# A change to a kernel

A Trainium2 kernel in Tile. Each change is traced through the code before it is run; then its result is given, and at the end why.

## The reference

~~~python
import numpy as np
import jax
import jax.numpy as jnp
def _softmax(x, axis=-1):
    return jax.nn.softmax(x, axis=axis)
def _gelu(x):
    return jax.nn.gelu(x, approximate=True)
def _silu(x):
    return jax.nn.silu(x)
def _sigmoid(x):
    return jax.nn.sigmoid(x)
def _layernorm(x, axis=-1, eps=1e-05):
    m = jnp.mean(x, axis=axis, keepdims=True)
    v = jnp.var(x, axis=axis, keepdims=True)
    return (x - m) / jnp.sqrt(v + eps)
def _scatter_add(tgt, idx, src, axis=0):
    return tgt.at[idx].add(src)
def _segment_sum(src, seg, n):
    return jax.ops.segment_sum(src, seg, n)
kernel_name = 'mk_gnn_preln_d1_gnn_r8_ce48a6'
def setup_inputs(seed: int=0):
    np.random.seed(seed)
    _w = jnp.asarray
    def _rec_inputs():
        import jax
        import jax.numpy as jnp
        _gk = jax.random.key(seed)
        x = -0.000202 + 1 * jax.random.normal(jax.random.fold_in(_gk, 1), (12500, 128), jnp.float32)
        src = jax.random.randint(jax.random.fold_in(_gk, 2), (400000,), 0, 12500, jnp.int32)
        dst = jax.random.randint(jax.random.fold_in(_gk, 3), (400000,), 0, 12500, jnp.int32)
        _o = jnp.argsort(dst, stable=True)
        src = src[_o]
        dst = dst[_o]
        edge_attr_32 = 0.000196303 + 1.00016 * jax.random.normal(jax.random.fold_in(_gk, 11), (400000, 32), jnp.float32)
        return (x, src, dst, edge_attr_32)
    x, src, dst, edge_attr_32 = _rec_inputs()
    def _L0_gnn_setup():
        import jax, jax.numpy as jnp
        import numpy as np
        N, E = (6250, 100000)
        ND, ED, OD = (128, 32, 128)
        key = jax.random.key(seed)
        ks = jax.random.split(key, 12)
        inp = {'x': jax.random.normal(ks[0], (N, ND), dtype=jnp.float32), 'ei': jax.random.randint(ks[1], (2, E), 0, N, dtype=jnp.int64), 'ea': jax.random.normal(ks[2], (E, ED), dtype=jnp.float32), 'w1': jax.random.normal(ks[3], (2 * ND + ED, OD), dtype=jnp.float32) / np.sqrt(2 * ND + ED), 'b1': jnp.zeros((OD,), dtype=jnp.float32), 'w2': jax.random.normal(ks[4], (OD, OD), dtype=jnp.float32) / np.sqrt(OD), 'b2': jnp.zeros((OD,), dtype=jnp.float32), 'w_ih': jax.random.normal(ks[5], (OD, 3 * ND), dtype=jnp.float32) / np.sqrt(OD), 'b_ih': jnp.zeros((3 * ND,), dtype=jnp.float32), 'w_hh': jax.random.normal(ks[6], (ND, 3 * ND), dtype=jnp.float32) / np.sqrt(ND), 'b_hh': jnp.zeros((3 * ND,), dtype=jnp.float32)}
        return inp
    _L0_gnn_all = _L0_gnn_setup()
    _L0_gnn_in = {k: v for k, v in _L0_gnn_all.items() if k in ('w1', 'b1', 'w2', 'b2', 'w_ih', 'b_ih', 'w_hh', 'b_hh')}
    del _L0_gnn_all
    return {'x': x, 'src': src, 'dst': dst, 'edge_attr_32': edge_attr_32, 'L0_gnn_w1': _L0_gnn_in['w1'], 'L0_gnn_b1': _L0_gnn_in['b1'], 'L0_gnn_w2': _L0_gnn_in['w2'], 'L0_gnn_b2': _L0_gnn_in['b2'], 'L0_gnn_w_ih': _L0_gnn_in['w_ih'], 'L0_gnn_b_ih': _L0_gnn_in['b_ih'], 'L0_gnn_w_hh': _L0_gnn_in['w_hh'], 'L0_gnn_b_hh': _L0_gnn_in['b_hh']}
def reference(x, src, dst, edge_attr_32, L0_gnn_w1, L0_gnn_b1, L0_gnn_w2, L0_gnn_b2, L0_gnn_w_ih, L0_gnn_b_ih, L0_gnn_w_hh, L0_gnn_b_hh):
    import jax
    import jax.numpy as jnp
    def _L0_gnn_ref(x, ei, ea, w1, b1, w2, b2, w_ih, b_ih, w_hh, b_hh):
        import jax, jax.numpy as jnp
        import numpy as np
        N, E = (6250, 100000)
        ND, ED, OD = (128, 32, 128)
        s, d = (ei[0], ei[1])
        h = jnp.concatenate([x[s], x[d], ea], axis=-1)
        m = jax.nn.relu(h @ w1 + b1) @ w2 + b2
        agg = jax.ops.segment_sum(m, d, num_segments=x.shape[0])
        gi = agg @ w_ih + b_ih
        gh = x @ w_hh + b_hh
        i_r, i_z, i_n = jnp.split(gi, 3, axis=-1)
        h_r, h_z, h_n = jnp.split(gh, 3, axis=-1)
        r = jax.nn.sigmoid(i_r + h_r)
        z = jax.nn.sigmoid(i_z + h_z)
        n = jnp.tanh(i_n + r * h_n)
        return (1.0 - z) * n + z * x
    edge_index = jnp.stack([src, dst])
    h = jnp.maximum(_layernorm(x, axis=-1), 0.0)
    x = x + _L0_gnn_ref(h, edge_index, edge_attr_32, L0_gnn_w1, L0_gnn_b1, L0_gnn_w2, L0_gnn_b2, L0_gnn_w_ih, L0_gnn_b_ih, L0_gnn_w_hh, L0_gnn_b_hh)
    return x
_drawn_inputs = setup_inputs
def setup_inputs(seed=0):
    import zlib
    import numpy as np
    out = dict(_drawn_inputs(seed))
    spreads = {'L0_gnn_b1': (0.0, 0.1),
     'L0_gnn_b2': (0.0, 0.1),
     'L0_gnn_b_ih': (0.0, 0.766),
     'L0_gnn_b_hh': (0.0, 0.8)}
    factors = {}
    for name, (base, spread) in spreads.items():
        noise = np.random.default_rng([zlib.crc32(name.encode()), seed]).standard_normal(out[name].shape)
        drawn = base * np.exp(spread * noise) if base else spread * noise
        out[name] = jnp.asarray(drawn.astype(out[name].dtype))
    for name, factor in factors.items():
        out[name] = (out[name] * factor).astype(out[name].dtype)
    return out
~~~

## The kernel

This version passes the check below.

~~~python
from contextlib import ExitStack
import concourse.bass as bass
import concourse.tile as tile
from concourse import mybir
from concourse._compat import with_exitstack
from concourse.masks import make_identity
F32 = mybir.dt.float32
F16 = mybir.dt.float16
I32 = mybir.dt.int32
U8 = mybir.dt.uint8
BF16 = mybir.dt.bfloat16
ET = mybir.EngineType
AF = mybir.ActivationFunctionType
ALU = mybir.AluOpType
AX = mybir.AxisListType
N, E, D, DE = 12500, 400000, 128, 32
T = E // 128
SUP = 20
GRP = 4
GPS = SUP // GRP
SUP0 = T % SUP
NS = T // SUP + 1
W = 128 - DE
V = 36
LAST = N - W
NT = -(-N // 128)
NFULL = N // 128
BAT = (4,) + (8,) * 11 + (NFULL - 92, 1)
RAW = 20
GBUFS = 19
EARLY = 11
PLACE = 8
LOAD = 32
STEP = {"act": 4, "dve": 4, "sp": 2}
SPREAD = {"act": 30, "dve": 46, "sp": 12}
NR = 12672
H_AT = 16512
SCALE = 16.0
ROW = 512
FREE, HOLD = -1, -2
@with_exitstack
def tile_gnn(ctx: ExitStack, tc: tile.TileContext, x, src, srcT, dstT, eaT, w1, b1, w2T, b2,
             wih, bih, whh, bhh, out):
    nc = tc.nc
    ctx.enter_context(tc.manual_schedule())
    const = ctx.enter_context(tc.tile_pool(name="const", bufs=1))
    hT_all = const.tile([128, N], F32, name="hT_all")
    h_bytes = hT_all.bitcast(U8)
    gp = ctx.enter_context(tc.tile_pool(name="gp", bufs=GBUFS))
    p2 = ctx.enter_context(tc.tile_pool(name="p2", bufs=2))
    p4 = ctx.enter_context(tc.tile_pool(name="p4", bufs=8))
    p3i = ctx.enter_context(tc.tile_pool(name="p3i", bufs=3))
    early = ExitStack()
    ge = early.enter_context(tc.tile_pool(name="ge", bufs=EARLY, side="right"))
    ps2 = ctx.enter_context(tc.tile_pool(name="ps2", bufs=2, space=bass.MemoryType.PSUM))
    ps1 = ctx.enter_context(tc.tile_pool(name="ps1", bufs=1, space=bass.MemoryType.PSUM))
    dram = ctx.enter_context(tc.tile_pool(name="dram", bufs=1, space=bass.MemoryType.DRAM))
    groups = []
    def tiles(k):
        return (0 if k == 0 else SUP0 + (k - 1) * SUP, SUP0 + k * SUP)
    for k in range(NS):
        t, end = tiles(k)
        while t < end:
            n = min(GRP, end - t)
            groups.append((k, t, n))
            t += n
    NG = len(groups)
    first = {}
    last = {}
    for g, (k, t, n) in enumerate(groups):
        first.setdefault(k, g)
        last[k] = g
    JOBS0 = 2 * EARLY + GBUFS
    BEGIN = {"act": JOBS0, "dve": JOBS0, "sp": JOBS0}
    mode, order = {}, {}
    for m, n in SPREAD.items():
        order[m] = []
    for m, n in SPREAD.items():
        lo = BEGIN[m] + 30
        for i in range(n):
            g = lo + int((i + 0.5) * (NG - 4 - lo) / n)
            while g in mode:
                g += 1
            mode[g] = m
            order[m].append(g)
    CH = PLACE * SUP
    src_i = {}
    def indices(c):
        if c * CH < T:
            n = min(CH, T - c * CH)
            src_i[c] = p3i.tile([128, CH], I32, name="src_i")
            nc.sync.dma_start(src_i[c][:, :n], srcT[:, c * CH:c * CH + n])
    indices(0)
    NPL = -(-NS // PLACE)
    dst_i = {}
    def dst_tile(c):
        if c >= NPL:
            return
        t0, t1 = tiles(c * PLACE)[0], tiles(min(NS, (c + 1) * PLACE) - 1)[1]
        dst_i[c] = p3i.tile([128, PLACE * SUP], I32, name="dst_i", bufs=2)
        nc.sync.dma_start(dst_i[c][:, :t1 - t0], dstT[:, t0:t1])
    ident = const.tile([128, 128], F32, name="ident")
    make_identity(nc, ident)
    ident_bf = const.tile([128, 128], BF16, name="ident_bf")
    nc.vector.tensor_copy(ident_bf, ident)
    unscale = const.tile([128, 128], F16, name="unscale")
    nc.vector.tensor_scalar(unscale, ident, 1.0 / SCALE, None, op0=ALU.mult)
    iota = const.tile([128, V], F16, name="iota")
    nc.gpsimd.iota(iota, pattern=[[1, V]], base=0, channel_multiplier=0,
                   allow_small_or_imprecise_dtypes=True)
    A = dram.tile([N, 2 * D], F16, name="A")
    stats = [dram.tile([NT * 128, 1], F32, name=f"stats{i}") for i in range(2)]
    S = dram.tile([NR, D + 1], F32, name="S")
    G = {}
    def early_group(g):
        return g < EARLY or EARLY + GBUFS <= g < 2 * EARLY + GBUFS
    taker, rings = {}, {True: [], False: []}
    for g in range(NG):
        if g not in mode:
            ring = rings[early_group(g)]
            size = EARLY if early_group(g) else GBUFS
            taker[g] = ring[-size] if len(ring) >= size else -1
            ring.append(g)
    def gather(g):
        if g >= NG:
            return
        if g in mode:
            return
        k, t0, n = groups[g]
        pool = ge if early_group(g) else gp
        G[g] = pool.tile([128, GRP, D], F32, name="G")
        table = x if g < RAW else A
        rows = G[g] if g < RAW else G[g].bitcast(F16)
        for j in range(n):
            c, i = divmod(t0 + j, CH)
            nc.gpsimd.indirect_dma_start(
                out=rows[:, j, :], out_offset=None, in_=table,
                in_offset=bass.IndirectOffsetOnAxis(ap=src_i[c][:, i:i + 1], axis=0))
    for g in range(RAW):
        gather(g)
    def sub(k, j):
        shift = max(0, tiles(k)[0] * 128 * N // E - LAST)
        return min(max(j * GRP * 128 * N // E - 8 + shift, 0), W - V)
    offs = const.tile([128, 2, SUP], F32, name="offs")
    OHB = [[const.tile([128, GRP, W], F32, name=f"OH{j}_{i}") for i in range(2)]
           for j in range(GPS)]
    for j in range(GPS):
        for i, k in enumerate((1, NS - 1)):
            nc.vector.memset(offs[:, i, j * GRP:(j + 1) * GRP], float(sub(k, j)))
            nc.vector.memset(OHB[j][i], 0.0)
    w1a = const.tile([128, D], F32, name="w1a")
    nc.scalar.dma_start(w1a, w1[0:128, :])
    eps = const.tile([128, 1], F32, name="eps")
    nc.vector.memset(eps, 1e-5)
    ones = const.tile([1, 128], F32, name="ones")
    nc.vector.memset(ones, 1.0)
    brow = const.tile([33, 512], F32, name="brow")
    nc.vector.memset(brow, 0.0)
    TOT = [const.tile([128, 2 * W], F32, name=f"TOT{i}") for i in range(2)]
    DEG = [const.tile([33, 2 * W], F32, name=f"DEG{i}") for i in range(2)]
    for i in range(2):
        nc.vector.memset(TOT[i], 0.0)
        nc.vector.memset(DEG[i], 0.0)
        nc.vector.memset(DEG[i][32:33, :W], 1.0)
    def bn(pool, xs, P, n):
        b = pool.tile([128, SUP, 6], F32, name="bn")
        mv = pool.tile([128, SUP, 2], F32, name="mv")
        for j in range(n):
            nc.vector.bn_stats(b[:P, j, :], xs(j))
        for j in range(n):
            nc.vector.bn_aggr(mv[:P, j, :], b[:P, j, :])
        return mv
    def bn_sqrt(pool, mv, P, n):
        s = pool.tile([128, SUP], F32, name="s")
        nc.scalar.activation(s[:P, :n], mv[:P, :n, 1], AF.Sqrt, bias=eps[:P, :])
        return mv, s
    def bn_fin(pool, st, mvs, P, n):
        mv, s = mvs
        y = pool.tile([128, SUP], F32, name="y")
        nc.vector.reciprocal(y[:P, :n], s[:P, :n])
        v = pool.tile([128, SUP], F32, name="v")
        nc.vector.tensor_scalar(v[:P, :n], mv[:P, :n, 1], 1e-5, -0.5, op0=ALU.add, op1=ALU.mult)
        nc.vector.tensor_tensor(v[:P, :n], v[:P, :n], y[:P, :n], op=ALU.mult)
        nc.vector.tensor_tensor(v[:P, :n], v[:P, :n], y[:P, :n], op=ALU.mult)
        nc.vector.scalar_tensor_tensor(st[:P, :n, 0], v[:P, :n], 1.5, y[:P, :n],
                                       op0=ALU.add, op1=ALU.mult)
        nc.vector.scalar_tensor_tensor(st[:P, :n, 1], mv[:P, :n, 0], -1.0, st[:P, :n, 0],
                                       op0=ALU.mult, op1=ALU.mult)
    def relu_norm(o, xi, st):
        nc.scalar.activation(o, xi, AF.Relu, bias=st[:, 1:2], scale=st[:, 0:1])
    st_all = const.tile([128, NT, 2], F32, name="st_all")
    nc.vector.memset(st_all[:, NFULL, :], 0.0)
    with tc.tile_pool(name="pp", bufs=3) as pp:
        bats = [(sum(BAT[:b]), n) for b, n in enumerate(BAT)]
        xs = {}
        def PB(b):
            return 128 if bats[b][0] < NFULL else N - NFULL * 128
        def nodes(t, i0, n, P):
            return t[i0 * 128:i0 * 128 + n * P, :].rearrange("(i p) f -> p i f", p=P)
        def load(b):
            if b < len(bats):
                i0, n = bats[b]
                P = PB(b)
                xs[b] = pp.tile([128, 8, D], F32, name="xs", bufs=5)
                nc.sync.dma_start(xs[b][:P, :n, :], nodes(x, i0, n, P))
        mvs, asb = {}, {}
        def stat(b):
            if b < len(bats):
                i0, n = bats[b]
                mvs[b] = bn(pp, lambda j: xs[b][:PB(b), j, :], PB(b), n)
        def sqr(b):
            if b < len(bats):
                mvs[b] = bn_sqrt(pp, mvs[b], PB(b), bats[b][1])
        def fin(b):
            if b < len(bats):
                i0, n = bats[b]
                bn_fin(pp, st_all[:, i0:i0 + n, :], mvs.pop(b), PB(b), n)
        for b in range(5):
            load(b)
        w1b = const.tile([128, D], F32, name="w1b")
        nc.sync.dma_start(w1b, w1[128:256, :])
        wih_s = const.tile([128, 3 * D], F32, name="wih_s")
        nc.sync.dma_start(wih_s, wih)
        whh_s = const.tile([128, 3 * D], F32, name="whh_s")
        nc.sync.dma_start(whh_s, whh)
        w2T_s = const.tile([128, D], F32, name="w2T_s")
        nc.sync.dma_start(w2T_s, w2T)
        b2_s = const.tile([128, 1], F32, name="b2_s")
        nc.sync.dma_start(b2_s, b2.rearrange("(f o) -> f o", o=1))
        rows = const.tile([1, 6 * D + D], F32, name="rows")
        nc.sync.dma_start(rows[:, 0:384], bih.rearrange("(o f) -> o f", o=1))
        nc.sync.dma_start(rows[:, 384:768], bhh.rearrange("(o f) -> o f", o=1))
        nc.sync.dma_start(rows[:, 768:896], b1.rearrange("(o f) -> o f", o=1))
        RW = []
        for i in range(3):
            r = const.tile([128, D], F32, name=f"RW{i}")
            nc.sync.dma_start(r[W:128, :], w1[256:288, :])
            RW.append(r)
        indices(1)
        base_d = const.tile([1, NS - 1], I32, name="base_d")
        nc.sync.dma_start(base_d, dstT[0:1, SUP0::SUP])
        dst_tile(0)
        stat(0)
        sqr(0)
        fin(0)
        stat(1)
        sqr(1)
        chunks = [(b, c) for b, (i0, n) in enumerate(bats) for c in range(0, n, 4)]
        def chunk(q):
            b, c = chunks[q]
            i0, n = bats[b]
            return b, i0, c, min(n, c + 4), PB(b), (i0 + c) * 128
        pts, pas = {}, {}
        NC = len(chunks)
        for q in range(NC + 3):
            if q < NC:
                b, i0, c, e, P, n0 = chunk(q)
                if c == 0:
                    stat(b + 2)
                    fin(b + 1)
            if 1 <= q <= NC:
                b, i0, c, e, P, n0 = chunk(q - 1)
                pts[q - 1] = ps2.tile([128, 512], F32, name="oh")
                for j in range(c, e):
                    nc.tensor.transpose(pts[q - 1][:, (j - c) * P:(j - c + 1) * P],
                                        xs[b][:P, j, :], ident[:P, :P])
                if e == bats[b][1]:
                    load(b + 5)
            if q >= 3:
                b, i0, c, e, P, n0 = chunk(q - 3)
                if c == 0:
                    asb[b] = pp.tile([128, 8, 2 * D], F16, name="asb", bufs=2)
                hi, lo = asb[b][:P, c:e, :D], asb[b][:P, c:e, D:]
                pa = pas.pop(q - 3)[:P, :e - c, :]
                nc.scalar.activation(hi, pa, AF.Copy, scale=SCALE)
            if q < NC:
                b, i0, c, e, P, n0 = chunk(q)
                for j in range(c, e):
                    relu_norm(xs[b][:P, j, :], xs[b][:P, j, :], st_all[:P, i0 + j, :])
                if e == bats[b][1]:
                    sqr(b + 2)
            if 1 <= q <= NC:
                b, i0, c, e, P, n0 = chunk(q - 1)
                copy = nc.scalar.copy if q % 4 == 0 else nc.vector.tensor_copy
                copy(hT_all[:, n0:n0 + (e - c) * P], pts.pop(q - 1)[:, :(e - c) * P])
            if q >= 3:
                b, i0, c, e, P, n0 = chunk(q - 3)
                nc.vector.scalar_tensor_tensor(lo, pa, SCALE, hi, op0=ALU.mult,
                                               op1=ALU.subtract)
                if e == bats[b][1]:
                    nc.sync.dma_start(nodes(A, i0, e, P), asb[b][:P, :e, :])
            if 2 <= q <= NC + 1:
                b, i0, c, e, P, n0 = chunk(q - 2)
                pas[q - 2] = ps2.tile([128, GRP, D], F32, name="pre")
                for j in range(c, e):
                    nc.tensor.matmul(pas[q - 2][:P, j - c, :],
                                     hT_all[:, n0 + (j - c) * P:n0 + (j - c + 1) * P], w1a,
                                     start=True, stop=True)
        pt = ps2.tile([128, 512], F32, name="oh")
        stT = pp.tile([NT, 2, 128], F32, name="stT", bufs=1)
        for i in range(2):
            nc.tensor.transpose(pt[:NT, i * 128:(i + 1) * 128], st_all[:, :, i], ident)
        nc.vector.tensor_copy(stT.rearrange("i c p -> i (c p)"), pt[:NT, :256])
        for i in range(2):
            nc.sync.dma_start(stats[i].rearrange("(i p) o -> i (p o)", p=128), stT[:, i, :])
    p3 = ctx.enter_context(tc.tile_pool(name="p3", bufs=3, reuse_waits="tile"))
    base_f = const.tile([1, NS], F32, name="base_f")
    nc.vector.tensor_copy(base_f[:, 1:], base_d)
    nc.vector.memset(base_f[:, 0:1], 0.0)
    nc.vector.tensor_scalar(base_f, base_f, float(LAST), 0.0, op0=ALU.min, op1=ALU.max)
    base_i = const.tile([1, NS], I32, name="base_i")
    nc.vector.tensor_copy(base_i, base_f)
    base_b = const.tile([128, NS], F32, name="base_b")
    pm = ps1.tile([128, 512], F32, name="misc")
    nc.tensor.matmul(pm[:, :NS], ones, base_f, start=True, stop=True)
    nc.vector.tensor_copy(base_b, pm[:, :NS])
    dloc = const.tile([128, T], F16, name="dloc")
    lim = const.tile([128, 2, NPL], F32, name="lim")
    def place(c):
        if c >= NPL:
            return
        k0, k1 = c * PLACE, min(NS, (c + 1) * PLACE)
        t0, t1 = tiles(k0)[0], tiles(k1 - 1)[1]
        df = p2.tile([128, PLACE * SUP], F32, name="dst_f")
        nc.vector.tensor_copy(df[:, :t1 - t0], dst_i.pop(c)[:, :t1 - t0])
        if k0 == 0:
            nc.vector.tensor_copy(dloc[:, :SUP0], df[:, :SUP0])
        kb = max(k0, 1)
        tb = tiles(kb)[0]
        nc.vector.tensor_tensor(
            dloc[:, tb:t1].rearrange("p (k t) -> p k t", t=SUP),
            df[:, tb - t0:t1 - t0].rearrange("p (k t) -> p k t", t=SUP),
            base_b[:, kb:k1, None].to_broadcast([128, k1 - kb, SUP]), op=ALU.subtract)
        if k0 == 0:
            nc.vector.tensor_tensor(dloc[:, :SUP0], dloc[:, :SUP0], offs[:, 0, :SUP0],
                                    op=ALU.subtract)
        ke = min(k1, NS - 1)
        te = tb + (ke - kb) * SUP
        v = dloc[:, tb:te].rearrange("p (k t) -> p k t", t=SUP)
        nc.vector.tensor_tensor(v, v, offs[:, 0:1, :].to_broadcast([128, ke - kb, SUP]),
                                op=ALU.subtract)
        if ke < k1:
            nc.vector.tensor_tensor(dloc[:, te:t1], dloc[:, te:t1], offs[:, 1, :],
                                    op=ALU.subtract)
        nc.vector.tensor_reduce(lim[:, 0, c:c + 1], dloc[:, t0:t1], AX.X, ALU.max)
        nc.vector.tensor_reduce(lim[:, 1, c:c + 1], dloc[:, t0:t1], AX.X, ALU.min)
    place(0)
    dst_tile(1)
    b1b = const.tile([128, D], F32, name="b1b")
    pm = ps1.tile([128, 512], F32, name="nd")
    nc.tensor.matmul(pm[:, :D], ones, rows[:, 768:896], start=True, stop=True)
    nc.vector.tensor_copy(b1b, pm[:, :D])
    w2ih = const.tile([128, 3 * D], F32, name="w2ih")
    delta_r = const.tile([1, NS - 1], F32, name="delta_r")
    delta_c = const.tile([1, NS - 1], F32, name="delta_c")
    delta_i = const.tile([1, NS - 1], I32, name="delta_i")
    def node_setup():
        nc.vector.tensor_tensor(delta_r, base_f[:, 1:], base_f[:, :-1], op=ALU.subtract)
        nc.vector.tensor_scalar(delta_c, delta_r, float(W), 0.0, op0=ALU.min, op1=ALU.max)
        nc.vector.tensor_copy(delta_i, delta_c)
        pm = ps1.tile([128, 512], F32, name="nd")
        nc.tensor.matmul(pm[:, :384], w2T_s, wih_s, start=True, stop=True)
        nc.vector.tensor_copy(w2ih, pm[:, :384])
        pm = ps1.tile([128, 512], F32, name="misc")
        nc.tensor.matmul(pm[0:1, :384], b2_s, wih_s, start=True, stop=True)
        nc.vector.tensor_copy(brow[0:1, :384], pm[0:1, :384])
        nc.vector.tensor_tensor(rows[:, 0:256], rows[:, 0:256], rows[:, 384:640], op=ALU.add)
        nc.vector.tensor_copy(brow[32:33, 0:384], rows[:, 0:384])
        nc.vector.tensor_copy(brow[32:33, 384:512], rows[:, 640:768])
    flag = const.tile([1, 1], I32, name="flag")
    def check_windows():
        m = const.tile([128, 2], F32, name="lim1")
        nc.vector.tensor_reduce(m[:, 0:1], lim[:, 0, :], AX.X, ALU.max)
        nc.vector.tensor_reduce(m[:, 1:2], lim[:, 1, :], AX.X, ALU.min)
        bad = const.tile([128, 2], F32, name="bad")
        nc.vector.tensor_scalar(bad[:, 0:1], m[:, 0:1], float(V - 1), None, op0=ALU.is_gt)
        nc.vector.tensor_scalar(bad[:, 1:2], m[:, 1:2], 0.0, None, op0=ALU.is_lt)
        one = const.tile([128, 1], F32, name="one")
        nc.vector.tensor_tensor(one, bad[:, 0:1], bad[:, 1:2], op=ALU.max)
        pm = ps1.tile([128, 512], F32, name="misc")
        nc.tensor.transpose(pm[0:1, :128], one, ident)
        f = const.tile([1, 4], F32, name="flags")
        nc.vector.tensor_reduce(f[:, 0:1], pm[0:1, :128], AX.X, ALU.max)
        nc.vector.tensor_tensor(delta_r, delta_r, delta_c, op=ALU.not_equal)
        nc.vector.tensor_reduce(f[:, 1:2], delta_r, AX.X, ALU.max)
        nc.vector.tensor_scalar(f[:, 2:3], base_f[:, NS - 1:NS], float(LAST), None,
                                op0=ALU.not_equal)
        nc.vector.tensor_reduce(f[:, 3:4], f[:, 0:3], AX.X, ALU.max)
        nc.vector.tensor_copy(flag, f[:, 3:4])
    Ls, xw, hT, regs, dcol, OH, RT, HE, SEG = ({} for _ in range(9))
    def fetch(k):
        if k >= NS:
            return
        t0, t1 = tiles(k)
        Ls[k] = p3.tile([128, SUP * 128], F32, name="L", bufs=2)
        nc.sync.dma_start(Ls[k][W:128, :(t1 - t0) * 128], eaT[:, t0 * 128:t1 * 128])
    def fetch_window(k):
        if k >= NS:
            return
        b = nc.sync.value_load(base_i[0:1, k:k + 1], min_val=0, max_val=LAST)
        regs[k] = b
        xw[k] = p4.tile([W, D], F32, name="xw")
        nc.sync.dma_start(xw[k], x[bass.ds(b, W), :])
        dcol[k] = p4.tile([W, GPS], F32, name="dcol")
    def window(k):
        if k >= NS:
            return
        b = nc.scalar.value_load(base_i[0:1, k:k + 1], min_val=0, max_val=LAST)
        hT[k] = p4.tile([128, W], F32, name="hT")
        nc.scalar.copy(hT[k], hT_all[:, bass.ds(b, W)])
        yield
        pm = ps1.tile([128, 512], F32, name="misc")
        nc.tensor.matmul(pm[:W, :D], hT[k], w1b, start=True, stop=True)
        yield
        nc.vector.tensor_tensor(RW[k % 3][:W, :], pm[:W, :D], b1b[:W, :], op=ALU.add)
    def onehot(g):
        if g >= NG:
            return
        k, t0, n = groups[g]
        j = g - first[k]
        o = sub(k, j)
        if o != sub(1, j):
            nc.vector.memset(OHB[j][k % 2], 0.0)
        OH[g] = OHB[j][k % 2]
        nc.vector.tensor_tensor(
            OH[g][:, :n, o:o + V], dloc[:, t0:t0 + n, None].to_broadcast([128, n, V]),
            iota[:, None, :].to_broadcast([128, n, V]), op=ALU.is_equal)
    def raw_h(g):
        if g < RAW:
            for j in range(groups[g][2]):
                relu_norm(G[g][:, j, :], G[g][:, j, :], HE[g][:, j, :])
    def raw_stats(g):
        if g < RAW:
            n = groups[g][2]
            HE[g] = bn_sqrt(p2, bn(p2, lambda j: G[g][:, j, :], 128, n), 128, n)
    def raw_fin(g):
        if g < RAW:
            n = groups[g][2]
            st = p2.tile([128, GRP, 2], F32, name="st_raw", bufs=4)
            bn_fin(p2, st[:, :n, :], HE[g], 128, n)
            HE[g] = st
    PT, PP = {}, {}
    def flip(g):
        if g >= NG:
            return
        k, t0, n = groups[g]
        PT[g] = ps2.tile([128, 512], F32, name="oh")
        for j in range(n):
            nc.tensor.transpose(PT[g].bitcast(BF16)[:W, j * 128:(j + 1) * 128],
                                OH[g].bitcast(BF16)[:, j, 1::2], ident_bf)
    def unflip(g):
        if g >= NG:
            return
        k, t0, n = groups[g]
        c0 = (t0 - tiles(k)[0]) * 128
        nc.scalar.activation(Ls[k][:W, c0:c0 + n * 128], PT.pop(g).bitcast(BF16)[:W, :n * 128], AF.Copy,
                             accum_out=dcol[k][:, g - first[k]:g - first[k] + 1])
        if g < RAW:
            pt = ps1.tile([128, 512], F32, name="misc")
            for j in range(n):
                nc.tensor.transpose(pt[:, j * 128:(j + 1) * 128], G[g][:, j, :], ident)
            hT = p3.tile([128, 512], F32, name="hTe", bufs=2)
            nc.vector.tensor_copy(hT[:, :n * 128], pt[:, :n * 128])
            HE[g] = hT
    def pre(g):
        if g >= NG:
            return
        k, t0, n = groups[g]
        c0 = (t0 - tiles(k)[0]) * 128
        PP[g] = ps2.tile([128, GRP, D], F32, name="pre")
        rows = g not in HE
        if rows:
            parts = G.pop(g).bitcast(F16)
            for i in range(2):
                nc.tensor.matmul(PP[g][:, :n, :], unscale, parts[:, :n, i * D:(i + 1) * D],
                                 start=i == 0, stop=False)
        for j in range(n):
            nc.tensor.matmul(PP[g][:, j, :], Ls[k][:, c0 + j * 128:c0 + (j + 1) * 128],
                             RW[k % 3], start=not rows, stop=rows and j == n - 1)
            if not rows:
                nc.tensor.matmul(PP[g][:, j, :], HE[g][:, j * 128:(j + 1) * 128], w1a,
                                 start=False, stop=True)
    def relu(g):
        if g >= NG:
            return
        n = groups[g][2]
        RT[g] = p3.tile([128, GRP, D], F32, name="R", bufs=3)
        nc.scalar.activation(RT[g][:, :n, :], PP.pop(g)[:, :n, :], AF.Relu)
        G.pop(g, None)
        HE.pop(g, None)
    def seg(g):
        k, t0, n = groups[g]
        if g == first[k]:
            SEG[k] = ps2.tile([128, 512], F32, name="seg")
        for j in range(n):
            o = 0 if g == first[k] and j == 0 else sub(k, g - first[k])
            e = W if g == first[k] and j == 0 else o + V
            nc.tensor.matmul(SEG[k][:, o:e], RT[g][:, j, :], OH[g][:, j, o:e],
                             start=(g == first[k] and j == 0), stop=(g == last[k] and j == n - 1))
        RT.pop(g)
        OH.pop(g)
    def carry(k, pm):
        cur, prv = TOT[k % 2], TOT[(k + 1) % 2]
        dcur, dprv = DEG[k % 2], DEG[(k + 1) % 2]
        if k == 0:
            nc.vector.tensor_copy(cur[:, :W], SEG[k][:, :W])
            nc.vector.tensor_copy(dcur[0:1, :W], pm[0:1, :W])
        else:
            d = nc.vector.value_load(delta_i[0:1, k - 1:k], min_val=0, max_val=W)
            nc.vector.tensor_tensor(cur[:, :W], SEG[k][:, :W], prv[:, bass.ds(d, W)], op=ALU.add)
            nc.vector.tensor_tensor(dcur[0:1, :W], pm[0:1, :W], dprv[0:1, bass.ds(d, W)],
                                    op=ALU.add)
    def gates_mm(pn, S, dg, hT):
        nc.tensor.matmul(pn[:W, :], dg, brow, start=True, stop=False)
        yield
        nc.tensor.matmul(pn[:W, 0:256], hT, whh_s[:, 0:256], start=False, stop=False)
        nc.tensor.matmul(pn[:W, 384:512], hT, whh_s[:, 256:384], start=False, stop=False)
        yield
        nc.tensor.matmul(pn[:W, 0:384], S, w2ih, start=False, stop=True)
    def gates(pn, xi, hT=None, h=None):
        rz = p2.tile([W, 256], F32, name="rz")
        nc.scalar.activation(rz, pn[:W, 0:256], AF.Sigmoid)
        yield 3
        t = p2.tile([W, D], F32, name="t")
        nc.vector.tensor_tensor(t, rz[:, 0:128], pn[:W, 384:512], op=ALU.mult)
        yield 1
        nc.vector.tensor_tensor(t, t, pn[:W, 256:384], op=ALU.add)
        yield 2
        if h is None:
            h = pn[:W, 256:384]
            nc.tensor.transpose(h, hT, ident)
        nn = p2.tile([W, D], F32, name="nn")
        nc.scalar.activation(nn, t, AF.Tanh)
        yield 2
        d = p2.tile([W, D], F32, name="d")
        nc.vector.tensor_tensor(d, h, nn, op=ALU.subtract)
        yield FREE
        o = p2.tile([W, D], F32, name="o")
        nc.vector.tensor_tensor(o, xi, nn, op=ALU.add)
        yield 1
        nc.vector.tensor_tensor(d, d, rz[:, 128:256], op=ALU.mult)
        yield 1
        nc.vector.tensor_tensor(o, o, d, op=ALU.add)
        yield o
    def node(k):
        ng = last[k] - first[k] + 1
        ds1 = p2.tile([W, 1], F32, name="ds1")
        nc.vector.tensor_reduce(ds1, dcol[k][:, :ng], AX.X, ALU.add)
        yield 1
        pn = ps1.tile([128, 512], F32, name="nd")
        nc.tensor.matmul(pn[0:1, :W], ds1, ident[:W, :W], start=True, stop=True)
        yield 2
        carry(k, pn)
        yield 2
        yield HOLD
        pn = ps1.tile([128, 512], F32, name="nd")
        for _ in gates_mm(pn, TOT[k % 2][:, :W], DEG[k % 2][:, :W], hT[k]):
            yield 1
        yield 2
        for o in gates(pn, xw[k], hT=hT[k]):
            yield o if isinstance(o, int) else 0
        yield 8
        nc.sync.dma_start(out[bass.ds(regs[k], W), :], o)
    pj = []
    late = ExitStack()
    by_hand = [g for m in ("sp", "act", "dve") for g in order[m]]
    NJ = len(by_hand)
    NSP = len(order["sp"])
    place_of = const.tile([NJ, 2], F32, name="place_of")
    for i, (to_sp, to_others) in enumerate(((ROW, 4), (0, H_AT))):
        nc.vector.memset(place_of[:, i:i + 1], float(to_others))
        nc.vector.memset(place_of[:NSP, i:i + 1], float(to_sp))
    A_bytes = A.bitcast(U8).rearrange("n f -> (n f)")
    at = const.tile([NJ, GRP * 128], I32, name="at")
    def job_indices(r):
        t0 = groups[by_hand[r]][1]
        nc.sync.dma_start(at[r:r + 1, :], src[t0 * 128:(t0 + GRP) * 128].rearrange(
            "(o e) -> o e", o=1))
    def one_by_one(m, g):
        k, t0, n = groups[g]
        et = {"act": ET.Activation, "dve": ET.DVE, "sp": ET.SP}[m]
        r = by_hand.index(g)
        if m == "sp":
            G[g] = pj[0].tile([128, GRP, D], F32, name="G_sp")
            rows = G[g].bitcast(U8)
        else:
            HE[g] = pj[0].tile([128, GRP * 128], F32, name=f"HE_{m}")
            he = HE[g].bitcast(U8)
        for e0 in range(0, n * 128, LOAD):
            low, high = (0, ROW * (N - 1)) if m == "sp" else (H_AT, H_AT + 4 * (N - 1))
            _, vals = nc.values_load_multi_w_load_instructions(
                at[r:r + 1, e0:e0 + LOAD], engines=[et], min_val=low, max_val=high,
                skip_runtime_bounds_check_because="src holds numbers of nodes")
            for i, v in enumerate(vals):
                e = e0 + i
                if m == "act":
                    nc.scalar.copy(he[:, e * 4:e * 4 + 4], h_bytes[:, bass.ds(v - H_AT, 4)])
                elif m == "dve":
                    nc.vector.tensor_reduce(he[:, e * 4:e * 4 + 4],
                                            h_bytes[:, bass.ds(v - H_AT, 4), None],
                                            AX.X, ALU.max)
                else:
                    nc.sync.dma_start(rows[e % 128:e % 128 + 1, e // 128, :],
                                      A_bytes[bass.ds(v, ROW)].rearrange("(o f) -> o f", o=1))
                if i % STEP[m] == STEP[m] - 1:
                    yield
    jobs = {}
    for m, gl in order.items():
        start = BEGIN[m]
        for g in gl:
            end = g - (8 if m == "sp" else 4)
            jobs.setdefault(start, []).append((m, g, end - start))
            start = end
    live = {}
    PH = 4
    def run_jobs(g, phase):
        if g == JOBS0 and phase == 0:
            early.close()
            pj.append(late.enter_context(tc.tile_pool(name="pj", bufs=2, side="right")))
        if phase == 0:
            for m, q, span in jobs.get(g, ()):
                steps = groups[q][2] * 128 // STEP[m]
                live[m] = [one_by_one(m, q), g, span, steps, 0]
        for m, job in list(live.items()):
            it, start, span, steps, done = job
            want = -(-steps * ((g - start) * PH + phase + 1) // (span * PH))
            while job[4] < want:
                job[4] += 1
                if next(it, "end") == "end":
                    del live[m]
                    break
    asked = [RAW]
    def gathers(g):
        while asked[0] < NG and (asked[0] in mode or taker[asked[0]] < g + 2):
            gather(asked[0])
            asked[0] += 1
    def run(it):
        for _ in it:
            pass
    gathers(0)
    fetch_window(0)
    fetch(0)
    fetch_window(1)
    fetch(1)
    fetch_window(2)
    run(window(0))
    run(window(1))
    for g in range(6):
        if g < 5:
            onehot(g)
        raw_stats(g)
        if g >= 1:
            raw_fin(g - 1)
            raw_h(g - 1)
        if 4 <= g:
            pre(g - 4)
        if 1 <= g < 5:
            flip(g - 1)
        if 2 <= g < 5:
            unflip(g - 2)
    relu(0)
    nodes_left = []
    windows_left = []
    def step_nodes(g):
        late_by = len(nodes_left) - 2
        ahead = 0
        for q in list(nodes_left):
            it, wait, free = q
            if wait == HOLD:
                wait = HOLD if g < RAW - 6 or ahead else 0
            elif wait > 1 and late_by <= 0:
                wait -= 1
            else:
                wait = next(it, None)
                if wait is None:
                    nodes_left.remove(q)
                elif wait == FREE:
                    q[2], wait = True, 0
            q[1] = wait
            if not q[2]:
                ahead += 1
                if wait != HOLD or ahead == 2:
                    break
    for g in range(NG):
        k, t0, n = groups[g]
        j = g - first[k]
        gathers(g)
        if j == 0:
            if k == 1:
                fetch(2)
            fetch_window(k + 3)
            if k:
                windows_left.append(window(k + 1))
                nodes_left.append([node(k - 1), 0, False])
        if j == 3:
            fetch(k + 2)
        if j == 0 and k % PLACE == 1:
            indices(k // PLACE + 2)
        if j == 0 and k % PLACE == 3:
            place(k // PLACE + 1)
            dst_tile(k // PLACE + 2)
        if g == NG - 40:
            check_windows()
        for r in range(3 * g, min(3 * g + 3, NJ)):
            job_indices(r)
        if g == JOBS0 - 2:
            nc.vector.tensor_scalar(at, at, place_of[:, 0:1], place_of[:, 1:2],
                                    op0=ALU.mult, op1=ALU.add)
        def step(left):
            if next(left[0], "end") == "end":
                left.pop(0)
        def other(phase):
            run_jobs(g, phase)
            if windows_left and phase % 2 == 0:
                step(windows_left)
            for _ in range(max(1, 2 * len(nodes_left) - 3)):
                step_nodes(g)
        other(0)
        raw_fin(g + 5)
        raw_stats(g + 6)
        onehot(g + 5)
        flip(g + 4)
        raw_h(g + 5)
        other(1)
        unflip(g + 3)
        pre(g + 2)
        other(2)
        relu(g + 1)
        seg(g)
        if g == 0:
            node_setup()
        other(3)
    nodes_left.append([node(NS - 1), 0, False])
    for it, _, _ in nodes_left:
        run(it)
    late.close()
    fb = ctx.enter_context(tc.tile_pool(name="fb", bufs=1, side="right"))
    def general_setup():
        z = fb.tile([128, 11 * (D + 1)], F32, name="z")
        nc.vector.memset(z, 0.0)
        Sv = S.rearrange("(p r) f -> p (r f)", p=128)
        for i in range(9):
            nc.sync.dma_start(Sv[:, i * 11 * (D + 1):(i + 1) * 11 * (D + 1)], z)
        low = fb.tile([128, 128], F32, name="low")
        nc.gpsimd.iota(low, pattern=[[-1, 128]], base=0, channel_multiplier=1,
                       allow_small_or_imprecise_dtypes=True)
        nc.vector.tensor_scalar(low, low, 0.0, None, op0=ALU.is_gt)
        spare = fb.tile([128, 1], F32, name="spare")
        nc.gpsimd.iota(spare, pattern=[[1, 1]], base=N, channel_multiplier=1,
                       allow_small_or_imprecise_dtypes=True)
        return low, spare
    def rows_of(o, table, idx):
        nc.gpsimd.indirect_dma_start(
            out=o, out_offset=None, in_=table,
            in_offset=bass.IndirectOffsetOnAxis(ap=idx[:, 0:1], axis=0))
    def general_edges(i, low, spare):
        isrc = fb.tile([128, 1], I32, name="isrc")
        nc.sync.dma_start(isrc, srcT[:, bass.ds(i, 1)])
        idst = fb.tile([128, 1], I32, name="idst")
        nc.sync.dma_start(idst, dstT[:, bass.ds(i, 1)])
        ea = fb.tile([128, 128], F32, name="ea")
        nc.sync.dma_start(ea[W:128, :], eaT[:, bass.ds(i * 128, 128)])
        parts = fb.tile([128, 2 * D], F16, name="parts")
        rows_of(parts, A, isrc)
        xd = fb.tile([128, D], F32, name="xd")
        rows_of(xd, x, idst)
        sd = [fb.tile([128, 1], F32, name=f"sd{i}") for i in range(2)]
        for i in range(2):
            rows_of(sd[i], stats[i], idst)
        nc.scalar.activation(xd, xd, AF.Relu, bias=sd[1], scale=sd[0])
        pm = ps1.tile([128, 512], F32, name="misc")
        nc.tensor.transpose(pm[:, :D], xd, ident)
        hT = fb.tile([128, D], F32, name="hT")
        nc.vector.tensor_copy(hT, pm[:, :D])
        pn = ps1.tile([128, 512], F32, name="nd")
        nc.tensor.matmul(pn[:, :D], hT, w1b, start=True, stop=False)
        nc.tensor.matmul(pn[:, :D], ea[W:128, :], RW[0][W:128, :], start=False, stop=True)
        R = fb.tile([128, D + 1], F32, name="R1")
        ag = fb.tile([128, D], F32, name="ag")
        nc.vector.tensor_tensor(ag, parts[:, :D], parts[:, D:], op=ALU.add)
        nc.vector.scalar_tensor_tensor(ag, ag, 1.0 / SCALE, b1b, op0=ALU.mult, op1=ALU.add)
        nc.vector.tensor_tensor(ag, ag, pn[:, :D], op=ALU.add)
        nc.scalar.activation(R[:, :D], ag, AF.Relu)
        nc.vector.memset(R[:, D:D + 1], 1.0)
        df = fb.tile([128, 1], F32, name="df")
        nc.vector.tensor_copy(df, idst)
        dw = fb.tile([128, 128], F32, name="dw")
        nc.vector.tensor_copy(dw, df.to_broadcast([128, 128]))
        pm = ps1.tile([128, 512], F32, name="misc")
        nc.tensor.transpose(pm[:, :128], dw, ident)
        M = fb.tile([128, 128], F32, name="M")
        nc.vector.tensor_tensor(M, pm[:, :128], dw, op=ALU.is_equal)
        pn = ps1.tile([128, 512], F32, name="nd")
        nc.tensor.matmul(pn[:, :D + 1], M, R, start=True, stop=True)
        nc.vector.tensor_tensor(M, M, low, op=ALU.mult)
        cnt = fb.tile([128, 1], F32, name="cnt")
        nc.vector.tensor_reduce(cnt, M, AX.X, ALU.max)
        mv = fb.tile([128, 1], F32, name="mv1")
        nc.vector.tensor_tensor(mv, spare, df, op=ALU.subtract)
        nc.vector.tensor_tensor(mv, mv, cnt, op=ALU.mult)
        nc.vector.tensor_tensor(mv, mv, df, op=ALU.add)
        ito = fb.tile([128, 1], I32, name="ito")
        nc.vector.tensor_copy(ito, mv)
        sg = fb.tile([128, D + 1], F32, name="sg")
        rows_of(sg, S, idst)
        nc.vector.tensor_tensor(sg, sg, pn[:, :D + 1], op=ALU.add)
        nc.gpsimd.indirect_dma_start(
            out=S, out_offset=bass.IndirectOffsetOnAxis(ap=ito[:, 0:1], axis=0),
            in_=sg, in_offset=None)
    def general_nodes(sl):
        xn = fb.tile([W, D], F32, name="xn")
        nc.sync.dma_start(xn, x[sl, :])
        sn = fb.tile([W, 2], F32, name="sn")
        for i in range(2):
            nc.sync.dma_start(sn[:, i:i + 1], stats[i][sl, :])
        Sn = fb.tile([W, D + 1], F32, name="Sn")
        nc.sync.dma_start(Sn, S[sl, :])
        h = fb.tile([W, D], F32, name="hn")
        relu_norm(h, xn, sn)
        pm = ps1.tile([128, 512], F32, name="misc")
        nc.tensor.transpose(pm[:, 0:W], h, ident[:W, :W])
        nc.tensor.transpose(pm[:, 128:128 + W], Sn[:, :D], ident[:W, :W])
        nc.tensor.transpose(pm[0:1, 256:256 + W], Sn[:, D:D + 1], ident[:W, :W])
        hT = fb.tile([128, W], F32, name="hnT")
        nc.vector.tensor_copy(hT, pm[:, 0:W])
        ST = fb.tile([128, W], F32, name="SnT")
        nc.vector.tensor_copy(ST, pm[:, 128:128 + W])
        nc.vector.tensor_copy(DEG[0][0:1, :W], pm[0:1, 256:256 + W])
        pn = ps1.tile([128, 512], F32, name="nd")
        for _ in gates_mm(pn, ST, DEG[0][:, :W], hT):
            pass
        for o in gates(pn, xn, h=h):
            pass
        nc.sync.dma_start(out[sl, :], o)
    f = nc.values_load(flag[0:1, 0:1], min_val=0, max_val=1)
    with tc.If(f == 1):
        consts = general_setup()
        with tc.For_i(0, T, 1) as i:
            general_edges(i, *consts)
        with tc.For_i(0, N // W, 1) as i:
            general_nodes(bass.ds(i * W, W))
        general_nodes(slice(LAST, N))
_OUTS = [((12500, 128), 'float32')]
def kernel(**inputs):
    import numpy as _np
    import concourse.bacc as _bacc
    import concourse.tile as _tile
    from concourse import mybir as _mybir
    from concourse.bass_utils import run_bass_kernel_spmd as _run
    a = {k: _np.asarray(v) for k, v in inputs.items()}
    ins = {
        "x": a["x"],
        "src": a["src"],
        "srcT": a["src"].reshape(T, 128).T,
        "dstT": a["dst"].reshape(T, 128).T,
        "eaT": a["edge_attr_32"].T,
        "w1": a["L0_gnn_w1"],
        "b1": a["L0_gnn_b1"],
        "w2T": a["L0_gnn_w2"].T,
        "b2": a["L0_gnn_b2"],
        "wih": a["L0_gnn_w_ih"],
        "bih": a["L0_gnn_b_ih"],
        "whh": a["L0_gnn_w_hh"],
        "bhh": a["L0_gnn_b_hh"],
    }
    nc = _bacc.Bacc("TRN2", target_bir_lowering=False, num_devices=1)
    arrays, args = {}, []
    for name, v in ins.items():
        v = _np.ascontiguousarray(v)
        arrays[f"in_{name}"] = v
        args.append(nc.dram_tensor(f"in_{name}", v.shape, _mybir.dt.from_np(v.dtype),
                                   kind="ExternalInput").ap())
    for i, (shape, dtype) in enumerate(_OUTS):
        dt = _mybir.dt.from_np(_np.dtype(dtype))
        args.append(nc.dram_tensor(f"out_{i}", shape, dt, kind="ExternalOutput").ap())
    with _tile.TileContext(nc) as tc:
        tile_gnn(tc, *args)
    r = _run(nc, [arrays], core_ids=[0])
    return r.results[0]["out_0"]
~~~

## The check

Each version is built for the chip and then run in the instruction-level simulator with its race detector on. The run must end, and the outputs must be finite and agree with the reference within bounds. A version can fail by a data race, a semaphore race, a deadlock, NaN or inf, wrong values, a read of memory that it has not written, or a refusal by the build. The simulator fills memory that was never written with NaN and refuses most reads of bytes that still belong to an earlier tile. Tile gives a tile its slot at its first write; tiles of one tag take their slots in the order in which the code first writes them, while other ready work may be reordered; a deadlock over slots is found when the kernel is built.

## Change 1, to the kernel above

~~~diff
--- before.py
+++ after.py
@@ -478,7 +478,7 @@
             nc.tensor.matmul(PP[g][:, j, :], Ls[k][:, c0 + j * 128:c0 + (j + 1) * 128],
                              RW[k % 3], start=not rows, stop=rows and j == n - 1)
             if not rows:
-                nc.tensor.matmul(PP[g][:, j, :], HE[g][:, j * 128:(j + 1) * 128], w1a,
+                nc.tensor.matmul(PP[g][:, j, :], HE[g][:, j * 128:(j + 1) * 128].bitcast(F32), w1a,
                                  start=False, stop=True)
     def relu(g):
         if g >= NG:
@@ -570,6 +570,9 @@
     for i, (to_sp, to_others) in enumerate(((ROW, 4), (0, H_AT))):
         nc.vector.memset(place_of[:, i:i + 1], float(to_others))
         nc.vector.memset(place_of[:NSP, i:i + 1], float(to_sp))
+    first_of_two = const.tile([128, 2], I32, name="first_of_two")
+    nc.vector.memset(first_of_two[:, 0:1], -1)
+    nc.vector.memset(first_of_two[:, 1:2], 0)
     A_bytes = A.bitcast(U8).rearrange("n f -> (n f)")
     at = const.tile([NJ, GRP * 128], I32, name="at")
     def job_indices(r):
@@ -584,7 +587,7 @@
             G[g] = pj[0].tile([128, GRP, D], F32, name="G_sp")
             rows = G[g].bitcast(U8)
         else:
-            HE[g] = pj[0].tile([128, GRP * 128], F32, name=f"HE_{m}")
+            HE[g] = pj[0].tile([128, GRP * 128], I32 if m == "dve" else F32, name=f"HE_{m}")
             he = HE[g].bitcast(U8)
         for e0 in range(0, n * 128, LOAD):
             low, high = (0, ROW * (N - 1)) if m == "sp" else (H_AT, H_AT + 4 * (N - 1))
@@ -596,12 +599,18 @@
                 if m == "act":
                     nc.scalar.copy(he[:, e * 4:e * 4 + 4], h_bytes[:, bass.ds(v - H_AT, 4)])
                 elif m == "dve":
-                    nc.vector.tensor_reduce(he[:, e * 4:e * 4 + 4],
-                                            h_bytes[:, bass.ds(v - H_AT, 4), None],
-                                            AX.X, ALU.max)
+                    if i % 2:
+                        a, b = (h_bytes[:, bass.ds(u - H_AT, 4)].bitcast(I32)
+                                for u in (vals[i - 1], v))
+                        nc.vector.tensor_scalar(HE[g].bitcast(I32)[:, e - 1:e + 1], first_of_two,
+                                                a, b, op0=ALU.bitwise_and, op1=ALU.bitwise_xor)
                 else:
                     nc.sync.dma_start(rows[e % 128:e % 128 + 1, e // 128, :],
                                       A_bytes[bass.ds(v, ROW)].rearrange("(o f) -> o f", o=1))
+                if m == "dve" and e == n * 128 - 1:
+                    two = HE[g].rearrange("p (e two) -> p e two", two=2)[:, :n * 64]
+                    nc.vector.tensor_tensor(two[:, :, 0], two[:, :, 0], two[:, :, 1],
+                                            op=ALU.bitwise_xor)
                 if i % STEP[m] == STEP[m] - 1:
                     yield
     jobs = {}
~~~

### Trace

**Step 1. The hunks in order.**
- `pre`: the stationary operand `HE[g][:, ...]` gains `.bitcast(F32)`.
- A const tile `first_of_two`, [128, 2] I32, is added. Column 0 is set to -1 and column 1 to 0.
- `HE_dve` becomes I32. Its shape, tag and 2048 bytes are unchanged.
- The dve branch of `one_by_one`: two one-element `tensor_reduce` copies become one `tensor_scalar` on every odd `i`, with two register-addressed [128, 1] scalars.
- At `e == n * 128 - 1`, one in-place strided `tensor_tensor` with `bitwise_xor` is added.

**Step 2. The arithmetic.** The instruction gives `(first_of_two & a) ^ b`. Element e-1 sees -1, so it becomes a ^ b. Element e sees 0, so it becomes b. The closing line computes `two[:, :, 0] ^ two[:, :, 1]` = a ^ b ^ b = a. Column e-1 then holds the value of `vals[i - 1]` and column e that of `v`, the same order as the old copies. Operand order does not matter to either operation. The bits match the reference path.

**Step 3. Is the path bit exact?** An fp32 ALU would destroy these patterns if they were converted. The Trainium skill's page on DVE scalar operands says that in bit-vector mode the stream passes raw bits, AND and XOR are exact on 32 bits, and a 4-byte pointer scalar arrives as raw bits. Both pointer scalars are I32, so the one dtype register for the pair is satisfied. The stream, the output and the scalars are all I32. In the final XOR both inputs and the output are I32 views of `HE[g]`. The mask must be all ones: `memset(first_of_two[:, 0:1], -1)` into an I32 tile writes -1, which is exact in fp32 as well as in integer form.

**Step 4. Loop by hand.** The first load has e0 = 0. At i = 0 nothing is issued. At i = 1, e = 1, elements 0:2 are written from `vals[0]` and `vals[1]`. At i = 3, elements 2:4 are written, then the generator yields. In a middle trip, e0 = 256 and i = 17 give e = 273, elements 272:274. In the last trip, e0 = 480 and i = 31 give e = 511, elements 510:512; then the XOR runs, then the yield. LOAD = 32 is even, so no pair crosses two loads. The pair's two values also fall within one step of four, so a yield never separates them. All 512 elements are written before the XOR reads them.

**Step 5. Is every dve group full?** T = 3125 and SUP0 = 5, so only window 0 has a group of one tile. Jobs lie above JOBS0 + 30 = 71, so n = 4 there. The view `two` is [128, 256, 2], and `[:, :n * 64]` takes all 256 pairs. No unwritten bytes are read.

**Step 6. Does the XOR come before `pre`?** The yields still number 512 / 4 = 128, equal to `steps`. A job ends at g-4: at phase 3 of iteration g-5, `want` reaches 128. The XOR is issued before the 128th yield. `pre(g)` is called at iteration g-2, three iterations later. The matmul reads the same tile through a bitcast, so the recorded dependence covers the XOR too. Correctly ordered.

**Step 7. Same-engine hazards.** The skill warns that DRAIN does not protect a VectorE read after write. The XOR reads what the preceding `tensor_scalar` wrote, but both are accesses to a tracked tile, not inside a critical section, so the framework places the wait. Neighbouring `tensor_scalar` instructions write disjoint pairs. `first_of_two` is written before the loop and `hT_all` in the prologue. The XOR's output and first input are the same pattern, element for element. It has no 2-port mode, so the partial-overlap caution does not apply. `tensor_scalar` may enter 2x_2P, since its dimension 2 is even on both sides, but its output does not overlap its input. That mode only blocks GpSimd for its duration.

**Step 8. The quadrant hang.** Every SBUF operand of the new Vector instructions starts at partition 0, so none of them has inputs in different quadrants.

**Step 9. Register-addressed scalars.** `h_bytes[:, bass.ds(u - H_AT, 4)].bitcast(I32)` turns four U8 columns into one I32 column. Values in `at` are 4·node + 16512, and subtracting H_AT leaves 4·node, a multiple of four and at most 49996. The end, 50000, is exactly the row of `hT_all`. How the builder rescales a register offset under a bitcast, and whether it encodes two such scalars in one instruction, is not printed, and the Trainium skill does not say. Nothing printed contradicts it. This is the main residual risk.

**Step 10. Address premise.** Does the new const tile move `hT_all` away from 16512? `hT_all` is the first tile of the first pool, and `first_of_two` is written much later. The base stays, and in any case the subtraction is symbolic.

**Step 11. Space in bytes, tiles rounded to 32.** The const pool sums to 98080 before the change and 98112 after it. `gp` is 19·2048 = 38912, giving 137024. `p2` is 9472, giving 146496. `p4` is 7424, giving 153920. `p3i` is 3200, giving 157120. `ge` is 22528, giving 179648. The peak is with `pp`: xs 20480, asb 8192, stT 1024 and statistics 2784, in all 32480, giving 212128. From 16512 up there are about 212,800 bytes, so about 700 remain. With `p3` (30720) in place of `pp` the sum is 210368. With `p3` and `pj` (12288), after `ge` closes, it is 200128. The extra 32 bytes fit.

**Step 12. The matmul operand.** For raw and act groups the tile is already F32, so the bitcast changes nothing. For dve groups it restores F32 over the same 512 bytes per 128 columns, matching `w1a`. The slot count and tag of `HE_dve` stay, so slot rotation is unchanged: `relu` pops the entry after the matmuls, as before.

**Step 13. Weighing.** No ordering, value or space fault was found. The riskiest access is the pair of register-addressed I32 pointer scalars; its range is closed by `low, high = ... (H_AT, H_AT + 4 * (N - 1))` and its bits by the final `bitwise_xor`. A build refusal of that operand form is the chief alternative. The forecast is that this version passes.

Verdict before the run: it passes the check (chance of passing: 77 in 100).

### Result

The version passed the check. It also gave the right result on a Trainium2 chip.

## Why change 1 passed

A near version produced NaN or inf:

~~~text
NonfiniteError: HE_dve_4153 has 47 nan elements, 0.286865234375%
~~~

From that version to this one:

~~~diff
--- before.py
+++ after.py
@@ -608,9 +608,10 @@
                     nc.sync.dma_start(rows[e % 128:e % 128 + 1, e // 128, :],
                                       A_bytes[bass.ds(v, ROW)].rearrange("(o f) -> o f", o=1))
+                if m == "dve" and e == n * 128 - 1:
+                    two = HE[g].rearrange("p (e two) -> p e two", two=2)[:, :n * 64]
+                    nc.vector.tensor_tensor(two[:, :, 0], two[:, :, 0], two[:, :, 1],
+                                            op=ALU.bitwise_xor)
                 if i % STEP[m] == STEP[m] - 1:
                     yield
-        if m == "dve":
-            two = HE[g].bitcast(I32).rearrange("p (e two) -> p e two", two=2)
-            nc.vector.tensor_tensor(two[:, :, 0], two[:, :, 0], two[:, :, 1], op=ALU.bitwise_xor)
     jobs = {}
     for m, gl in order.items():
~~~

The closing XOR could most easily have been lost. Each pair first holds a ^ b in column e-1 and b in column e; only the last `tensor_tensor` turns a ^ b into a. `run_jobs` calls `next` up to `want`, which reaches 128 at phase 3 of the iteration before a job's end. A dve job has 512 / 4 = 128 yields. At the next phase 0, `live[m] = [...]` puts the following job in its place, because `start = end`, so code behind the 128th yield is never reached. The condition `if m == "dve" and e == n * 128 - 1:` stands ahead of that yield, so the XOR is issued.

The near version had it after the loop. Every dve job but the last, which has no successor and gets a further `next`, lost its XOR, and even columns kept a ^ b. After Relu the values are not negative; one in [1, 2) and one in [2, 4) have exponents 127 and 128, whose XOR is 255, a NaN pattern when the mantissas differ. The message counts 47 NaN as 0.286865234375%, which is 47 of 16384 = 128 × 128, likely one `HE[g][:, j * 128:(j + 1) * 128]` operand in `pre`. The rule comes from the code of `run_jobs`.

The trace in hindsight. The forecast was right. Step 6 decided it: it counted 128 yields against `steps` and set the XOR before the 128th. It did not spell out that `live[m]` is overwritten at the next phase 0, which is what makes that position necessary. The byte sums of step 11, recounted, hold: 98112 for const, 212128 at the peak, about 700 left. Step 9 left open whether two register-addressed I32 scalars under a bitcast can be built; the pass in the simulator and the right result on the chip settle that. They also bear out the raw-bit argument of step 3.

To carry over. When work is added to a generator that a scheduler advances by a fixed count and then replaces, count the `next` calls and check that the new instruction stands before the last yield that is sure to be reached.
